# A change to a kernel

A Trainium2 kernel in raw Bass. Each change is traced through the code before it is run; then its result is given, and at the end why.

## The inputs

From the reference program:

~~~python
kernel_name = 'mk_conv_preact_d4_conv_nchw16_r2_52a106'
~~~

The reference program's inputs, by name, type and shape:

~~~text
x: float32 [8, 16, 64, 64]
L0_conv_W: float32 [4, 4, 48, 48, 3, 3]
L0_conv_b: float32 [4, 4, 48]
L1_conv_weight: float32 [16, 16, 3, 3]
L2_conv_base_weight: float32 [16, 16, 9, 9]
L2_conv_spline_weight: float32 [16, 16, 9, 9, 8]
L2_conv_spline_scaler: float32 [16, 16, 9, 9]
L2_conv_bias_weight: float32 [16]
L3_conv_combinator: float32 [16, 144]
L3_conv_bias: float32 [16]
~~~

## The kernel

This version passes the check below. Parts that the changes do not touch are left out, as marked.

~~~python
from contextlib import ExitStack
import numpy as np
import concourse.bass as bass
from concourse import mybir
P = 128
C = 16
YI = 8
YB = 8
WD = 64
PW = WD + 2
PIX = YB * WD
B = 8
CB_COLUMNS = 48
OUT_SPLIT = 4
KAN_AFTER = 4
RING = 4
HALVES = 2
NB = B // HALVES
HALO = 2 * C
K3 = 3
NG = 3
KC = K3 * C
TAP_BLOCKS = 9
TRIPLE = 3
CHUNKS = TRIPLE + 1
MAIN_TILES = 27
TILES = 36
FSLOTS = 8
BASES = 8
NJ = 2
FEATS = BASES + 1
HALO_FEATS = 3
EDGE_TILES = 2 * HALO_FEATS
RING2 = 6
RIGHT, UP, DOWN = range(3)
GN_EPS = 1e-5
class Count:
    def __init__(self):
        self.base, self.n = 0, 0
    def next(self):
        self.n += 1
        return self.base + self.n
    def enter(self, base):
        self.base, self.n = base, 0
def lattice():
    cells = []
    for col in range(4):
# ... lines 48 to 65 left out
def halo_tiles(ins):
    return 1 if len(ins) == NG else len(ins)
def halo_dmas(ins):
    return 2 * NG if len(ins) == NG else 2 * K3
def build(nc, x, l0w, l0b, l1w, l2base, l2spline, l2scale, l2bias, l3w, l3bias, consts, out):
    F32, F32R = mybir.dt.float32, mybir.dt.float32r
    ALU, ACT = mybir.AluOpType, mybir.ActivationFunctionType
    cells = lattice()
    NC = len(cells)
    tiles_before, outs_before, chunks_before, halo_before = [0], [0], [0], [0]
# ... lines 76 to 80 left out
    TH, OH, CH, HH = tiles_before[-1], outs_before[-1], chunks_before[-1], halo_before[-1]
    assert CH % 2 == 0
    T_AT = [HALVES * TH, HALVES * TH + 2 * B, HALVES * TH + 2 * B + EDGE_TILES + FEATS * B]
    O_AT = {1: HALVES * OH, 3: HALVES * OH + B}
    C_AT = [HALVES * CH, HALVES * CH + CHUNKS, HALVES * CH + 2 * CHUNKS]
    ORDER = [("rows", 0), ("rows", 1)]
    for b in range(B):
        ORDER += [("halo", b)] + ([("rows", b + 2)] if b + 2 < B else [])
    ORDER_AT = {tile: n + 1 for n, tile in enumerate(ORDER)}
    FILL_AT = [HALVES * NC, HALVES * NC + 1, HALVES * NC + 2]
    ctx = ExitStack()
    with ctx:
        def sb(name, shape, dt=F32):
            return ctx.enter_context(nc.sbuf_tensor(name, shape, dt))
        def sem(name):
            return ctx.enter_context(nc.semaphore(name))
        X = sb("X", [P, B, PIX])
        S = sb("S", [P, 7, NB, YB, PW])
        F = sb("F", [P, FSLOTS, 2, YB, PW], F32R)
        W = sb("W", [P, 2, 2, TILES, P], F32R)
        HS = sb("HS", [3 * HALO, 4, YB, PW])
        RAW = sb("RAW", [NG * C, NG * C * 9])
        RAWR = sb("RAWR", [NG * C, TAP_BLOCKS, KC])
        WT = sb("WT", [KC, 2, TAP_BLOCKS * NG * C], F32R)
        SEL = sb("SEL", [KC, TRIPLE * P + NG * 3 * HALO], F32R)
        RAW_ONE = [sb(f"RAW_ONE{i}", [C, C * 9]) for i in range(2)]
        KAN = sb("KAN", [P, FEATS * K3, KC])
        G = sb("G", [P, P])
        CB = sb("CB", [P, CB_COLUMNS])
        IDF = sb("IDF", [NG * C, NG * C])
        BN_IN = sb("BN_IN", [NG * C, C])
        BN_REP = sb("BN_REP", [NG * C, YI, C])
        BIAS = sb("BIAS", [P, NG * C])
        OB_IN = sb("OB_IN", [2, C])
        OB_REP = sb("OB_REP", [2, YI, C])
        OB = sb("OB", [P, 2])
        STATS = sb("STATS", [P, B, 6])
        MV = sb("MV", [P, B, 2])
        GM = sb("GM", [P, B, 2])
        NV = sb("NV", [P, B])
        VE = sb("VE", [P, B])
        MASK = CB[:, BASES + 3:BASES + 5]
        BAND = CB[:, BASES + 5:BASES + 5 + YI]
        OWN = CB[:, BASES + 5 + YI:BASES + 5 + 2 * YI]
        REP = CB[:, BASES + 5 + 2 * YI:BASES + 5 + 2 * YI + C]
        NHALF = sb("NHALF", [P, B])
        RS = sb("RS", [P, B])
        NBI = sb("NBI", [P, B])
        flat = S[:, :, :, :, :].rearrange("p a b y w -> p (a b y w)")
        TS = YB * PW
        def carve(k, rows=YB):
            at = int((NB + k) * TS)
            return flat[:, at:at + rows * PW].rearrange("p (y w) -> p y w", w=PW)
        NS1 = [carve(10 + r * (YB + 2) / YB, YB + 2) for r in range(RING)]
        H1 = [carve(6 + r) for r in range(RING)]
        NS = [carve(4), carve(5)]
        NS3 = NS + [carve(1), carve(2)]
        ZERO = carve(0)
        UA = [carve(6 + i) for i in range(3)]
        TA = [carve(9 + i) for i in range(3)]
        TB = [carve(12 + i) for i in range(3)]
        A2 = [carve(15 + i) for i in range(3)]
        B2 = [carve(18 + i) for i in range(3)]
        FT = [carve(21 + i) for i in range(3)]
        assert NB + 24 <= 7 * NB
        PB = [ctx.enter_context(nc.psum_tensor(f"PB{i}", [P, 512], F32)) for i in range(8)]
        OUT_BANK = PB[0:3]
        BUILD_HI, BUILD_LO = PB[3:5], PB[5:7]
        TR_BANK = PB[7]
        RUN = (YB - 1) * PW
        image_tiles = [len(ins) + halo_tiles(ins) for _, ins, _ in cells]
        STAT_BANK = PB[2]
        SEL_IN = flat[0:KC, 3 * NB * TS:3 * NB * TS + TRIPLE * P + NG * 3 * HALO]
        x_loaded = [sem(f"x_loaded{h}") for h in range(HALVES)]
        x_loaded_pool = [sem(f"x_loaded_pool{h}") for h in range(HALVES)]
        single_loaded = sem("single_loaded")
        halo_rows = [sem(f"halo_rows{r}") for r in range(RING2)]
        ring_loaded = [sem(f"ring_loaded{r}") for r in range(RING)]
        const_loaded = sem("const_loaded")
        taps_loaded = sem("taps_loaded")
        kan_loaded = sem("kan_loaded")
        kan_chunk = sem("kan_chunk")
        pool_step = sem("pool_step")
        halo_loaded = [sem("halo_loaded0"), sem("halo_loaded1")]
        w_clear = sem("w_clear")
        hs_clear = sem("hs_clear")
# ... lines 167 to 179 left out
        dve_step = sem("dve_step")
        act_step = sem("act_step")
        hi_ready = sem("hi_ready")
        lo_ready = sem("lo_ready")
        out_done = sem("out_done")
        evac_done = sem("evac_done")
        tile_used = sem("tile_used")
        added = sem("added")
# ... lines 188 to 196 left out
        basis_u = sem("basis_u")
        basis_a = sem("basis_a")
        basis_b = sem("basis_b")
        basis_b3 = sem("basis_b3")
        feat_ready = sem("feat_ready")
        passed = {name: sem("passed_" + name) for name in ("sp", "pe", "dve", "pool")}
        scratch_clear = sem("scratch_clear")
# ... lines 204 to 207 left out
        XV = X[:, :, :].rearrange("p b (y x) -> p b y x", x=WD)
        SV = S[:, :, :, :, 1:WD + 1]
        SF = S[:, :, :, :, :].rearrange("p s b y w -> p s b (y w)")
        HF = HS[:, :, :, :].rearrange("p a y w -> p a (y w)")
        def ximg(b):
            return X[:, bass.ds(b, 1), :].rearrange("p a (y x) -> p (a y) x", x=WD)
        def ximg_flat(b):
            return X[:, bass.ds(b, 1), :].rearrange("p a n -> p (a n)")
        CHUNKS_AT = [(0,), (1,), (2, 3), ()]
        TURN_AT = 2
        def out_bank(outs, o, b):
            return OUT_BANK[o] if len(outs) > 1 else OUT_BANK[b % 2]
        def flat2(a):
            return a.rearrange("p y w -> p (y w)")
        def pass_wait(eng, counter):
            eng.sem_inc(counter, 1)
        def at_half(h, per, n):
            return n if h is None else h * per + n
        PAIR = 2 * FEATS
        ENTRIES = [(par, t) for par in range(2) for t in range(FEATS)]
        EDGES = [(par, FEATS + t) for par in range(2) for t in range(HALO_FEATS)]
        BASES_PER_PAIR = 2 * BASES
        PER = FEATS + 3
        FEAT_LAG, HI_LAG, LO_LAG = 2, 3, 4
        TAIL_AT, UPDATE2_AT, TAIL2_AT, UPDATE_AT = 2, 7, 11, 16
        def image_slice(b):
            return slice(b, b + 1) if isinstance(b, int) else bass.ds(b, 1)
        def sections(eng, lag):
            yield True, 0, range(-EDGE_TILES, PAIR)
            with eng.Fori(1, B // 2) as i:
                yield False, i, range(PAIR)
            if lag:
                yield False, B // 2, range(lag)
        def entry(first, q):
            return EDGES[q + EDGE_TILES] if first and q < 0 else ENTRIES[q % PAIR]
        def bases_to(q):
            tiles = range(0, q + 1) if q >= 0 else range(q + 1, 0)
            n = sum(1 for k in tiles if ENTRIES[k % PAIR][1] < BASES)
            return n if q >= 0 else -n
        def edge_bases_to(q):
            return q + 1
        def basis_count(first, i, q):
            return i * BASES_PER_PAIR + (EDGE_TILES + (edge_bases_to(q) if first and q < 0 else bases_to(q)))
        def tile_count(i, q):
            return i * PAIR + (EDGE_TILES + q + 1)
        SPARE = W[0:3 * HALO, 0, :, K3 * NG:MAIN_TILES, :].rearrange("p a t m -> p a (t m)")
        def halo_tile(par, t):
            if par == 0 or t == 0:
                k = t if par == 0 else HALO_FEATS
                return SPARE[:, :, k * TS:(k + 1) * TS]
            return F[0:3 * HALO, RING2 + t - 1].rearrange("p a y w -> p a (y w)")
        def tile_part(first, q, part):
            par, t = entry(first, q)
            if t >= FEATS:
                return halo_tile(par, t - FEATS)[:, part].rearrange("p (y w) -> p y w", w=PW)
            return F[:, q % RING2, part]
        def basis_parts(t):
            return P if t < BASES else (0, 3 * HALO, 3 * HALO, 2 * HALO)[t - BASES]
        LINKS_PER_IMAGE = 5
        PAIR_LINKS = PAIR + 2 * LINKS_PER_IMAGE
        KAN_COLUMNS = FEATS * K3 * C
        def chunk_source(bank, chunk, columns):
            rows, n = (P, columns) if chunk < TRIPLE else (3 * HALO, columns // K3)
            return bank[0:rows, 0:n].rearrange("p (t c) -> p t c", c=C)
        def chunk_parts(part, parity, chunk, n_tiles):
            if chunk < TRIPLE:
                return [(W[:, parity, part, 0:n_tiles, j * C:(j + 1) * C], BAND[:, j:j + 1])
                        for j in range(chunk, YI, TRIPLE)]
            return [(W[0:3 * HALO, parity, part, MAIN_TILES:MAIN_TILES + n_tiles, j * C:(j + 1) * C],
                     MASK[0:3 * HALO, side:side + 1]) for side, j in ((0, 0), (1, YI - 1))]
        CELL_COLUMNS = [len(ins) * K3 * NG * C for _, ins, _ in cells]
        CELL_COLUMNS.append(K3 * NG * C)
        @block.sync
        def _(sp):
# ... lines 282 to 287 left out
            def wait_both(sem_a, a, sem_b, b):
                sp.wait_ge(sem_a, a)
                pass_wait(sp, passed["sp"])
                sp.wait_ge(sem_b, b)
                pass_wait(sp, passed["sp"])
            def load_taps(k):
                sp.dma_start(RAW[:, :], l0w[k // 4, k % 4].rearrange("o i k d -> o (i k d)"))\
                  .then_inc(taps_loaded, 16)
# ... lines 296 to 298 left out
            with sp.Fori(0, HALVES) as h:
                for k, (_, ins, outs) in enumerate(cells):
                    for b in range(NB):
# ... lines 302 to 306 left out
                        if b >= 2:
                            wait_both(written, n, lo_ready, h * TH + (tiles_before[k] + (b - 1) * image_tiles[k]))
                        elif k:
                            before = tiles_before[k] - (1 - b) * image_tiles[k - 1]
                            wait_both(written, n, lo_ready, h * TH + before)
                        else:
                            sp.wait_ge(written, n)
                        if len(ins) == NG:
                            for g, s in enumerate(ins):
# ... lines 316 to 318 left out
                                sp.dma_start(HF[bot:bot + C, par * 2, 0:RUN],
                                             SF[0:C, s, b, PW:YB * PW]).then_inc(halo_loaded[par], 16)
                        else:
                            slots = slice(ins[0], ins[-1] + 1, max(ins[-1] - ins[0], 1))
# ... lines 323 to 329 left out
                        if b == 0:
                            sp.wait_ge(taps_ready, h * NC + (k + 2))
                            pass_wait(sp, passed["sp"])
                            load_taps((k + 2) % NC)
            def halo_block(blk, r):
                src = flat2(NS1[r] if blk == 1 else NS3[r])
                dst = flat2(H1[r]) if blk == 1 else HF[:, r]
                for g in range(K3):
                    top, bot = HALO * g, HALO * g + C
                    if blk == 1:
                        n = YB * PW - 2
                        pieces = ((dst[top:top + C, 1:1 + n], src[P - C:P, g:g + n]),
                                  (dst[bot:bot + C, 1:1 + n], src[0:C, 2 * PW + g:2 * PW + g + n]))
                    else:
                        n = RUN - 2
                        pieces = ((dst[top:top + C, PW + 1:PW + 1 + n], src[P - C:P, g:g + n]),
                                  (dst[bot:bot + C, 1:1 + n], src[0:C, PW + g:PW + g + n]))
                    for to, source in pieces:
                        sp.dma_start(to, source).then_inc(ring_loaded[r], 16)
            ov = out.rearrange("b c (yb yi) w -> b yi c yb w", yi=YI)
            for b in range(B):
                sp.wait_ge(xn_ready, B + b + 1)
                if b >= RING:
                    sp.wait_ge(lo_ready, T_AT[0] + ORDER_AT["halo", b - RING])
                halo_block(1, b % RING)
            for first, i, tiles in sections(sp, 0):
                for q in tiles:
                    if q < 0:
                        continue
                    par, t = ENTRIES[q]
                    sp.wait_ge(lo_ready, T_AT[1] + tile_count(i, q))
                    pass_wait(sp, passed["sp"])
                    if not first:
                        sp.wait_ge(tile_used, i * (2 * PER) + ((par - 2) * PER + FEATS + t // HALO_FEATS + 1))
                        pass_wait(sp, passed["sp"])
                    src = F[:, q % RING2].rearrange("p a y w -> p a (y w)").bitcast(F32)
                    dst = halo_tile(par, t // HALO_FEATS).bitcast(F32)
                    top, bot = HALO * (t % HALO_FEATS), HALO * (t % HALO_FEATS) + C
                    sp.dma_start(dst[top:top + C, :, PW:YB * PW], src[P - C:P, :, 0:RUN])\
                      .then_inc(halo_rows[q % RING2], 16)
                    sp.dma_start(dst[bot:bot + C, :, 0:RUN], src[0:C, :, PW:YB * PW])\
                      .then_inc(halo_rows[q % RING2], 16)
            for b in range(B + 2):
                if b < B:
                    sp.wait_ge(xn_ready, 3 * B + b + 1)
                    sp.wait_ge(lo_ready, T_AT[2] + (ORDER_AT["halo", b - RING] if b >= RING else 0))
                    halo_block(3, b % RING)
                if b >= 2:
# ... lines 378 to 382 left out
        def _(pool):
# ... lines 384 to 393 left out
            def norm(cols, images, n):
                pool.wait_ge(nv_ready, n)
                pass_wait(pool, passed["pool"])
                pool.tensor_tensor(RS[:, images], VE[:, cols], NHALF[:, cols], ALU.pow).then_inc(pool_norm, 1)
                pool.wait_ge(pool_norm, n)
                pass_wait(pool, passed["pool"])
                pool.tensor_tensor(NBI[:, images], GM[:, cols, 0], RS[:, images], ALU.mult).then_inc(norm_ready, 1)
            def rearrange_taps(kind, n):
                if n:
# ... lines 403 to 425 left out
            SPL = flat[:, o0:o1].rearrange("o (j a n s) -> o j a n s", j=NJ, a=9, n=9)
            SPF = flat[:, o0:o1].rearrange("o (q s) -> o q s", s=BASES)
            SCL = flat[:, o1:o2]
            BAS = flat[:, o2:o3]
            BAV = BAS.rearrange("o (j a n) -> o j a n", j=NJ, a=9)
            SUM = SPF.rearrange("o (j a n) s -> o j a (n s)", j=NJ, a=9)
            TWO = flat[:, o3:o3 + FEATS * 9 * NJ].rearrange("o (q j) -> o q j", j=NJ)
            def load_kan():
                for g in range(C // NJ):
                    js, rows = slice(g * NJ, (g + 1) * NJ), slice(C * g, C * (g + 1))
                    pool.dma_start(flat[rows, o0:o1],
                                   l2spline[:, js].rearrange("o j a n s -> o (j a n s)")).then_inc(kan_loaded, 16)
                    pool.dma_start(SCL[rows], l2scale[:, js].rearrange("o j a n -> o (j a n)"))\
                        .then_inc(kan_loaded, 16)
                    pool.dma_start(BAS[rows], l2base[:, js].rearrange("o j a n -> o (j a n)")).then_inc(kan_loaded, 16)
            def kan_taps():
                pool.wait_ge(kan_loaded, 3 * 16 * (C // NJ))
                scl = SCL.rearrange("o (q s) -> o q s", s=1).broadcast_to([P, NJ * 81, BASES])
                pool.tensor_tensor(SPF, SPF, scl, ALU.mult).then_inc(pool_step, 1)
                steps = 1
                for a in range(1, 9):
                    pool.wait_ge(pool_step, steps)
                    pool.tensor_tensor(SUM[:, :, 0], SUM[:, :, 0], SUM[:, :, a], ALU.add).then_inc(pool_step, 1)
                    pool.tensor_tensor(BAV[:, :, 0], BAV[:, :, 0], BAV[:, :, a], ALU.add).then_inc(pool_step, 1)
                    steps += 2
                pool.wait_ge(pool_step, steps)
                n = BASES * 9
                for j in range(NJ):
                    dst = TWO[:, 0:n, j].rearrange("o (s d k) -> o s d k", s=BASES, d=K3)
                    src = SPL[:, j, 0].rearrange("o (k d) s -> o s d k", d=K3)
                    pool.tensor_scalar(dst, src, -1.0 / 6.0, None, ALU.mult)
                    dst = TWO[:, n:n + 9, j].rearrange("o (d k) -> o d k", d=K3)
                    last = pool.tensor_copy(dst, BAV[:, j, 0].rearrange("o (k d) -> o d k", d=K3))
                last.then_inc(pool_step, 1)
                pool.wait_ge(pool_step, steps + 1)
                kan = KAN[:, :, :].rearrange("o q (k c) -> o (q k) c", c=C)
                for g in range(C // NJ):
                    last = pool.tensor_scalar(kan[:, :, g * NJ:(g + 1) * NJ], TWO, OWN[:, g:g + 1], None, ALU.mult)
                last.then_inc(kan_chunk, 1)
# ... lines 465 to 472 left out
            for h in range(HALVES):
                for n in range(h * NC + 2, (h + 1) * NC + 2):
                    if n < HALVES * NC:
                        rearrange_taps("cell", n)
                    elif n == HALVES * NC:
                        rearrange_taps("circular", n)
                    if n == (HALVES - 1) * NC + last_reader + 3:
                        pool.wait_ge(evac_done, h * OH + outs_before[last_reader + 1])
                        load_kan()
                    if n == HALVES * NC:
                        kan_taps()
                with pool.Fori(0, NB // 2) as i:
                    for par in range(2):
                        norm(slice(par, par + 1), bass.ds(i * 2 + (h * NB + par), 1), i * 2 + (h * NB + par + 2))
            rearrange_taps("conv", FILL_AT[1])
            with pool.Fori(0, B // 2) as i:
                for par in range(2):
                    norm(slice(par, par + 1), bass.ds(i * 2 + par, 1), i * 2 + (2 + par + B))
            for first, i, tiles in sections(pool, TAIL2_AT + 3):
                for q in tiles:
                    if q == TAIL_AT + 2 and not first:
# ... lines 494 to 499 left out
                    pt, n = basis_parts(t), basis_count(first, i, q)
                    pool.wait_ge(basis_a, n)
                    pool.tensor_tensor(A2[q % 3][0:pt], A2[q % 3][0:pt], TA[q % 3][0:pt], ALU.mult)
                    pool.wait_ge(basis_b, n)
# ... lines 504 to 511 left out
        def basis_act(act, normalise):
            act.wait_ge(out_done, O_AT[3])
            for first, i, tiles in sections(act, HI_LAG):
                for e in tiles:
                    if not i is B // 2:
                        par, t = entry(first, e)
                        if t == 0:
                            if not first:
                                act.wait_ge(feat_ready, tile_count(i, (par - 1) * FEATS - 1))
                            normalise(NS[par][:, :, 1:WD + 1], i * 2 + par, i * 2 + (par + 2 + B)).then_inc(xn_ready, 1)
                            act.wait_ge(xn_ready, i * 2 + (2 * B + par + 1))
                        src, parts = (NS[par], P) if t < FEATS else (ZERO, 3 * HALO)
                        if not (first and e - 3 < -EDGE_TILES):
                            act.wait_ge(feat_ready, tile_count(i, e - 3))
                        u, tb, b2 = UA[e % 3], TB[e % 3], B2[e % 3]
                        pt = basis_parts(t)
                        if pt:
                            col = t if t < BASES else t - 1
                            last = act.activation(u[0:pt], src[0:pt], ACT.Abs, scale=2.5, bias=CB[0:pt, col:col + 1])
                        if pt < parts:
                            last = act.activation(u[pt:parts], src[pt:parts], ACT.Tanh, scale=0.5)
                        last.then_inc(basis_u, 1)
                        if pt:
                            n = basis_count(first, i, e)
                            act.wait_ge(basis_u, tile_count(i, e))
                            act.activation(tb[0:pt], u[0:pt], ACT.Relu, scale=-1.0, bias=1.0).then_inc(act_step, 1)
                    q = e - HI_LAG
                    if not (first and q < -EDGE_TILES):
                        t = entry(first, q)[1]
                        parts = P if t < FEATS else 3 * HALO
                        if t < FEATS and not (first and q < RING2):
                            k, use = q - RING2, q // RING2
                            act.wait_ge(tile_used, i * (2 * PER) + (k // FEATS * PER + k % FEATS + 1))
                            act.wait_ge(halo_rows[q % RING2], i * (PAIR // RING2 * 32) + use * 32)
                        act.wait_ge(feat_ready, tile_count(i, q))
                        act.activation(tile_part(first, q, 0), FT[q % 3][0:parts], ACT.Copy).then_inc(hi_ready, 1)
                    if not i is B // 2 and pt:
                        act.wait_ge(act_step, n)
                        act.activation(b2[0:pt], tb[0:pt], ACT.Square).then_inc(basis_b, 1)
        @block.scalar
        def _(act):
# ... lines 553 to 566 left out
            def turned_hi_part(columns, n):
                act.wait_ge(turned, n)
                act.activation(WT[:, 0, 0:columns], TR_BANK[0:KC, 0:columns], ACT.Copy).then_inc(turned_hi, 1)
            def banded(columns, parity, h, at, chunks=range(CHUNKS)):
                for c in chunks:
                    act.wait_ge(chunk_hi, at_half(h, CH, at + c + 1))
                    src = chunk_source(BUILD_HI[(at + c) % 2], c, columns)
                    for dst, mask in chunk_parts(0, parity, c, src.shape[1]):
                        last = act.activation(dst, src, ACT.Copy, scale=mask)
                    last.then_inc(w_hi, 1)
            def normalise(dst, b, n):
                act.wait_ge(norm_ready, n)
                return act.activation(dst, ximg(b), ACT.Identity, bias=NBI[:, bass.ds(b, 1)],
                                      scale=RS[:, bass.ds(b, 1)])
            def split_hi(h, k, b):
# ... lines 582 to 585 left out
                else:
                    act.wait_ge(evac_done, h * OH + (outs_before[k - 1] + (b + 1) * len(cells[k - 1][2])))
                if b >= 2:
                    act.wait_ge(out_done, h * OH + (outs_before[k] + (b - 1) * len(cells[k][2])))
                elif k:
                    act.wait_ge(out_done, h * OH + (outs_before[k] - (1 - b) * len(cells[k - 1][2])))
                for g, s in enumerate(ins):
                    act.activation(F[:, par * 4 + g, 0, :, 1:WD + 1], SV[:, s, b], ACT.Copy)\
                       .then_inc(hi_ready, 1)
                n = len(ins)
                loads = halo_before[k] + (b // 2 + 1) * halo_dmas(ins) * 16
                act.wait_ge(halo_loaded[par], h * HH + loads)
                for t in range(halo_tiles(ins)):
                    act.activation(F[0:3 * HALO, par * 4 + n + t, 0, :, 1:WD + 1],
                                   HS[:, par * 2 + t, :, 1:WD + 1], ACT.Copy).then_inc(hi_ready, 1)
            act.wait_ge(f_clear, 1)
            act.wait_ge(w_clear, 1)
            turned_hi_part(CELL_COLUMNS[0], 1)
            banded(CELL_COLUMNS[0], 0, None, 0)
            with act.Fori(0, HALVES) as h:
# ... lines 606 to 609 left out
                for k, (cell, ins, outs) in enumerate(cells):
                    if k == 3:
                        act.wait_ge(slot_clear, 1)
                    for b in range(NB):
# ... lines 614 to 617 left out
                        for o, (group, slot) in enumerate(outs):
                            act.wait_ge(out_done, h * OH + (outs_before[k] + b * len(outs) + o + 1))
                            act.activation(SV[:, slot, b],
                                           out_bank(outs, o, b)[:, :].rearrange("p (y x) -> p y x", x=WD), ACT.Relu,
                                           bias=BIAS[:, cell * NG + group:cell * NG + group + 1])\
                               .then_inc(evac_done, 1)
                        banded(CELL_COLUMNS[k + 1], (k + 1) % 2, h, chunks_before[k + 1], CHUNKS_AT[b])
                        if b == TURN_AT and k + 2 <= NC:
                            turned_hi_part(CELL_COLUMNS[k + 2], h * NC + (k + 3))
            def split_rows(blk, b):
                r = b % RING
                dst = NS1[r] if blk == 1 else NS3[r]
                if blk == 3 and b < RING:
                    act.wait_ge(tile_used, PER * B)
                else:
                    act.wait_ge(out_done, O_AT[blk] + max(b - RING + 1, 0))
                rows = slice(1, YB + 1) if blk == 1 else slice(0, YB)
                last = normalise(dst[:, rows, 1:WD + 1], b, b + (2 + (blk - 1) * B))
                if blk == 1:
                    for col, src in ((0, WD - 1), (WD + 1, 0)):
                        last = act.activation(dst[:, rows, col:col + 1], ximg(b)[:, :, src:src + 1], ACT.Identity,
                                              bias=NBI[:, bass.ds(b, 1)], scale=RS[:, bass.ds(b, 1)])
                    last.then_inc(columns_round, 1)
                    act.wait_ge(columns_round, b + 1)
                    for row, src in ((0, YB), (YB + 1, 1)):
                        last = act.activation(dst[:, row:row + 1], dst[:, src:src + 1], ACT.Copy)
                last.then_inc(xn_ready, 1)
                act.wait_ge(xn_ready, b + (blk * B + 1))
                act.activation(F[:, r * 2, 0], dst[:, rows], ACT.Copy).then_inc(hi_ready, 1)
            def split_halo(blk, b):
                r = b % RING
                halo = H1[r] if blk == 1 else HS[:, r]
                act.wait_ge(ring_loaded[r], (b // RING + (0 if blk == 1 else B // RING) + 1) * (2 * K3 * 16))
                act.activation(F[0:3 * HALO, r * 2 + 1, 0, :, 1:WD + 1], halo[0:3 * HALO, :, 1:WD + 1], ACT.Copy)\
                   .then_inc(hi_ready, 1)
            act.wait_ge(scratch_clear, 1)
            for tile, b in ORDER:
                split_rows(1, b) if tile == "rows" else split_halo(1, b)
                if (tile, b) == ORDER[KAN_AFTER]:
                    turned_hi_part(KAN_COLUMNS, FILL_AT[1] + 1)
                    banded(KAN_COLUMNS, 1, None, C_AT[1])
                    turned_hi_part(CELL_COLUMNS[NC], FILL_AT[2] + 1)
            banded(CELL_COLUMNS[NC], 0, None, C_AT[2])
            basis_act(act, normalise)
            for tile, b in ORDER:
                split_rows(3, b) if tile == "rows" else split_halo(3, b)
        @block.vector
        def _(dve):
# ... lines 666 to 679 left out
            for b in range(B):
# ... lines 681 to 683 left out
                last = nc.vector.bn_stats(STATS[:, b], X[:, b])
            last.then_inc(dve_step, 1)
            dve.wait_ge(dve_step, steps.next())
            for b in range(B):
                last = nc.vector.bn_aggr(MV[:, b], STATS[:, b])
            last.then_inc(dve_step, 1)
            dve.wait_ge(dve_step, steps.next())
            def squares(cols):
                m, v = MV[:, cols, 0], MV[:, cols, 1]
                nc.vector.tensor_tensor(NV[:, cols], m, m, ALU.mult).then_inc(dve_step, 1)
                dve.wait_ge(dve_step, steps.next())
                nc.vector.scalar_tensor_tensor(v, v, GN_EPS, NV[:, cols], ALU.add, ALU.add).then_inc(mv_ready, 1)
            def group_stats(cols, n):
                dve.wait_ge(group_ready, n)
                g = GM[:, cols, :].rearrange("p b a -> p (b a)")
                nc.vector.tensor_scalar(g, STAT_BANK[:, 2 * cols.start:2 * cols.stop], -1.0, None, ALU.mult)\
                    .then_inc(dve_step, 1)
                dve.wait_ge(dve_step, steps.next())
                m, v = GM[:, cols, 0], GM[:, cols, 1]
                nc.vector.tensor_tensor(NV[:, cols], m, m, ALU.mult).then_inc(dve_step, 1)
                dve.wait_ge(dve_step, steps.next())
                nc.vector.scalar_tensor_tensor(VE[:, cols], NV[:, cols], -1.0, v, ALU.mult, ALU.subtract)\
                    .then_inc(nv_ready, 1)
            def image_stats(b, par):
                nc.vector.bn_stats(STATS[:, par], ximg_flat(b)).then_inc(dve_step, 1)
                dve.wait_ge(dve_step, steps.next())
                pass_wait(dve, passed["dve"])
                nc.vector.bn_aggr(MV[:, par], STATS[:, par]).then_inc(dve_step, 1)
                dve.wait_ge(dve_step, steps.next())
                squares(slice(par, par + 1))
            squares(slice(0, B))
# ... lines 715 to 718 left out
            def turned_lo_part(columns, n):
                dve.wait_ge(turned_hi, n)
                nc.vector.tensor_tensor(WT[:, 1, 0:columns], TR_BANK[0:KC, 0:columns],
                                        WT[:, 0, 0:columns].bitcast(F32), ALU.subtract).then_inc(turned_lo, 1)
            def banded(columns, parity, h, at, chunks=range(CHUNKS)):
                for c in chunks:
                    dve.wait_ge(chunk_lo, at_half(h, CH, at + c + 1))
                    src = chunk_source(BUILD_LO[(at + c) % 2], c, columns)
                    for dst, mask in chunk_parts(1, parity, c, src.shape[1]):
                        last = nc.vector.tensor_scalar(dst, src, mask, None, ALU.mult)
                    last.then_inc(w_lo, 1)
            def split_lo(h, k, b):
# ... lines 731 to 733 left out
                for g, s in enumerate(ins):
                    dve.wait_ge(hi_ready, h * TH + (at + g + 1))
                    nc.vector.tensor_tensor(F[:, par * 4 + g, 1, :, 1:WD + 1], SV[:, s, b],
                                            F[:, par * 4 + g, 0, :, 1:WD + 1].bitcast(F32), ALU.subtract)\
                        .then_inc(lo_ready, 1)
                for t in range(halo_tiles(ins)):
                    slot = par * 4 + n + t
                    dve.wait_ge(hi_ready, h * TH + (at + n + t + 1))
                    nc.vector.tensor_tensor(F[0:3 * HALO, slot, 1, :, 1:WD + 1], HS[:, par * 2 + t, :, 1:WD + 1],
                                            F[0:3 * HALO, slot, 0, :, 1:WD + 1].bitcast(F32), ALU.subtract)\
                        .then_inc(lo_ready, 1)
            def tail(b, par, blk):
                dve.wait_ge(norm_ready, b + (1 + blk * B))
                group_stats(slice(par, par + 1), b + (2 + blk * B))
# ... lines 748 to 751 left out
            with dve.Fori(0, HALVES) as h:
# ... lines 753 to 755 left out
                for k, (cell, ins, outs) in enumerate(cells):
                    for b in range(NB):
# ... lines 758 to 764 left out
                        if k == NC - 1:
                            img = h * NB + b
                            dve.wait_ge(evac_done, h * OH + (outs_before[k] + b + 1))
                            nc.vector.tensor_tensor(ximg(img), ximg(img), SV[:, outs[0][1], b], ALU.add)\
                                .then_inc(added, 1)
                            dve.wait_ge(added, img + 1)
                            pass_wait(dve, passed["dve"])
                            image_stats(img, b % 2)
                            if b:
                                tail(h * NB + (b - 1), (b - 1) % 2, 0)
                tail(h * NB + (NB - 1), (NB - 1) % 2, 0)
                assert steps.n == half_links
            steps.enter(links0 + HALVES * half_links)
            for image in NS3:
                for col in (0, WD + 1):
                    nc.vector.memset(image[:, :, col:col + 1], 0.0)
            last = nc.vector.memset(ZERO, 0.0)
            last.then_inc(scratch_clear, 1)
            def split_rows(blk, b):
                r = b % RING
                src = NS1[r][:, 1:YB + 1] if blk == 1 else NS3[r]
                dve.wait_ge(hi_ready, T_AT[blk - 1] + ORDER_AT["rows", b])
                nc.vector.tensor_tensor(F[:, r * 2, 1], src, F[:, r * 2, 0].bitcast(F32), ALU.subtract)\
                    .then_inc(lo_ready, 1)
            def split_halo(blk, b):
                r = b % RING
                halo = H1[r] if blk == 1 else HS[:, r]
                dve.wait_ge(hi_ready, T_AT[blk - 1] + ORDER_AT["halo", b])
                nc.vector.tensor_tensor(F[0:3 * HALO, r * 2 + 1, 1, :, 1:WD + 1], halo[0:3 * HALO, :, 1:WD + 1],
                                        F[0:3 * HALO, r * 2 + 1, 0, :, 1:WD + 1].bitcast(F32), ALU.subtract)\
                    .then_inc(lo_ready, 1)
            def update(blk, b, par):
                if blk == 2:
                    dve.wait_ge(tile_used, b * PER + PER)
                else:
                    dve.wait_ge(out_done, b + (O_AT[blk] + 1))
                psum, ximage = OUT_BANK[par][:, :], ximg_flat(b)
                if blk == 1:
                    nc.vector.tensor_tensor(ximage, psum, ximage, ALU.add).then_inc(added, 1)
                elif blk == 2:
                    nc.vector.scalar_tensor_tensor(ximage, psum, OB[:, 0:1], ximage, ALU.add, ALU.add)\
                        .then_inc(added, 1)
                else:
                    nc.vector.scalar_tensor_tensor(ximage, psum, OB[:, 1:2], ximage, ALU.add, ALU.add)\
                        .then_inc(out_staged, 1)
                if blk < 3:
                    dve.wait_ge(added, b + (blk * B + 1))
                    pass_wait(dve, passed["dve"])
                    image_stats(b, par)
# ... lines 814 to 831 left out
            for first, i, tiles in sections(dve, TAIL2_AT + 1):
# ... lines 833 to 835 left out
                    steps.enter((i - 1) * PAIR_LINKS + links2)
                last_section = i is B // 2
                for e in tiles:
                    if not last_section:
                        t = entry(first, e)[1]
                        pt = basis_parts(t)
                        parts = P if t < FEATS else 3 * HALO
                        u, a, a2 = UA[e % 3], TA[e % 3], A2[e % 3]
                        dve.wait_ge(basis_u, tile_count(i, e))
                        if pt:
                            last = nc.vector.tensor_scalar(a[0:pt], u[0:pt], 2.0, 2.0, ALU.min, ALU.subtract)
                        if pt < parts:
                            last = nc.vector.tensor_scalar(a[pt:parts], u[pt:parts], 0.5, 0.5, ALU.mult, ALU.add)
                        last.then_inc(dve_step, 1)
                    q = e - LO_LAG
                    if not (first and q < -EDGE_TILES) and not (last_section and q >= 0):
                        parts = P if entry(first, q)[1] < FEATS else 3 * HALO
                        dve.wait_ge(feat_ready, tile_count(i, q))
                        dve.wait_ge(hi_ready, T_AT[1] + tile_count(i, q))
                        nc.vector.tensor_tensor(tile_part(first, q, 1), FT[q % 3][0:parts],
                                                tile_part(first, q, 0).bitcast(F32), ALU.subtract)\
                            .then_inc(lo_ready, 1)
                    if not last_section:
                        dve.wait_ge(dve_step, steps.next())
                        if pt:
                            nc.vector.tensor_tensor(a2[0:pt], a[0:pt], a[0:pt], ALU.mult).then_inc(basis_a, 1)
                    q = e - FEAT_LAG
                    if not (first and q < -EDGE_TILES) and not (last_section and q >= 0):
                        par, t = entry(first, q)
                        pt = basis_parts(t)
                        parts, src = (P, NS[par]) if t < FEATS else (3 * HALO, ZERO)
                        if last_section:
                            dve.wait_ge(lo_ready, T_AT[1] + tile_count(i, q - 3))
                        if pt < parts:
                            last = nc.vector.tensor_tensor(FT[q % 3][pt:parts], TA[q % 3][pt:parts], src[pt:parts],
                                                           ALU.mult)
                        if pt:
                            dve.wait_ge(basis_b3, basis_count(first, i, q))
                            last = nc.vector.scalar_tensor_tensor(
                                flat2(FT[q % 3])[0:pt], flat2(TB[q % 3])[0:pt], 4.0, flat2(A2[q % 3])[0:pt],
                                ALU.mult, ALU.add)
                        last.then_inc(feat_ready, 1)
                    if not first and e == TAIL_AT:
                        tail(i * 2 - 2, 0, 2)
                    if not first and e == UPDATE2_AT:
                        update(2, i * 2 - 1, 1)
                    if not first and e == TAIL2_AT:
                        tail(i * 2 - 1, 1, 2)
                    if e == UPDATE_AT:
                        update(2, i * 2, 0)
                if not first and not last_section:
                    assert steps.n == PAIR_LINKS
# ... lines 888 to 896 left out
        def _(pe):
# ... lines 898 to 906 left out
            def group_means(par, n):
                pe.wait_ge(nv_ready, n - 1)
                pe.wait_ge(mv_ready, n)
                nc.tensor.matmul(STAT_BANK[:, 2 * par:2 * par + 2], G[:, :], MV[:, par, :],
                                 start=True, stop=True).then_inc(group_ready, 1)
            def turn_taps(src, co, columns):
                for q in range(columns // co):
                    lhs, rhs = (src[0:co, q, :], IDF[0:co, 0:co]) if src is RAWR else (src[:, q, :], REP)
                    last = nc.tensor.matmul(TR_BANK[0:KC, q * co:(q + 1) * co], lhs, rhs, start=True, stop=True)
                last.then_inc(turned, 1)
            def turn_cell(k, h, n):
                pe.wait_ge(taps_ready, at_half(h, NC, n))
                pass_wait(pe, passed["pe"])
                turn_taps(RAWR, NG * C, CELL_COLUMNS[k])
            def halo_taps(columns, part, g, kan):
                if kan:
                    return WT[:, part, :].rearrange("k (t g n) -> k g t n", t=K3, g=K3)[:, g]
                n = K3 * NG * C
                if columns == NG * n:
                    return WT[:, part, g * n:(g + 1) * n]
                return WT[:, part, :].rearrange("k (i d o) -> k d i o", i=NG, d=K3)[:, g, 0:columns // n]
# ... lines 928 to 946 left out
            ALL_DX = range(K3)
            PRODUCTS = ((0, 0), (0, 1), (1, 0))
            def convolve(bank, parity, terms, open_, close):
                todo = [(tile + i * step, slot, rows, dx, wp, fp) for tile, step, slot, rows, shifts in terms
                        for i, dx in enumerate(shifts) for wp, fp in PRODUCTS]
                for n, (tile, slot, rows, dx, wp, fp) in enumerate(todo):
                    if isinstance(slot, int):
                        moving = F[0:rows, slot, fp]
                    else:
                        moving = slot[:, fp].rearrange("p (y w) -> p y w", w=PW)
                    last = nc.tensor.matmul(bank[:, :].rearrange("p (y x) -> p y x", x=WD),
                                            W[0:rows, parity, wp, tile, :], moving[:, :, dx:dx + WD],
                                            start=open_ and n == 0, stop=close and n == len(todo) - 1)
                return last
            def cell_step(h, k, b, par):
                _, ins, outs = cells[k]
                n, m = len(ins), len(outs)
                if par == 0:
                    pe.wait_ge(w_hi, h * CH + chunks_before[k + 1])
                    pe.wait_ge(w_lo, h * CH + chunks_before[k + 1])
                    if k:
                        pe.wait_ge(evac_done, h * OH + outs_before[k])
                at = b * image_tiles[k] + (tiles_before[k] + image_tiles[k])
                pe.wait_ge(hi_ready, h * TH + at)
                pe.wait_ge(lo_ready, h * TH + at)
                for o, (group, _) in enumerate(outs):
                    if m > 1:
                        if not (k == 0 and isinstance(b, int) and b == 0):
                            pe.wait_ge(evac_done, h * OH + (b * m + (outs_before[k] - m + o + 1)))
                    elif not (k == 0 and isinstance(b, int) and b < 2):
                        pe.wait_ge(evac_done, h * OH + (b + (outs_before[k] - 1)))
                    terms = [(g * K3 * NG + group, NG, par * 4 + g, P, ALL_DX) for g in range(n)]
                    if n == NG:
# ... lines 980 to 1000 left out
            def block_step(blk, b):
                par, slot = b % 2, b % RING * 2
                pe.wait_ge(hi_ready, T_AT[blk - 1] + ORDER_AT["halo", b])
                pe.wait_ge(lo_ready, T_AT[blk - 1] + ORDER_AT["halo", b])
                convolve(OUT_BANK[par], 0, [(0, NG, slot, P, ALL_DX), (MAIN_TILES, 0, slot + 1, 3 * HALO, (1,))],
                         True, True).then_inc(out_done, 1)
# ... lines 1007 to 1054 left out
_INS = ["x", "L0_conv_W", "L0_conv_b", "L1_conv_weight", "L2_conv_base_weight", "L2_conv_spline_weight",
# ... lines 1056 to 1086 left out
def kernel(**inputs):
# ... lines 1088 to 1091 left out
    for name in _INS:
        a = np.ascontiguousarray(inputs[name])
        arrays[f"in_{name}"] = a
        args.append(nc.dram_tensor(f"in_{name}", a.shape, mybir.dt.from_np(a.dtype), kind="ExternalInput").ap())
    consts = shape_constants()
    arrays["in_consts"] = consts
    args.append(nc.dram_tensor("in_consts", consts.shape, mybir.dt.float32, kind="ExternalInput").ap())
    out = nc.dram_tensor("out_0", (B, C, YI * YB, WD), mybir.dt.float32, kind="ExternalOutput").ap()
# ... lines 1100 to 1103 left out
~~~

## The check

Each version is built for the chip and then run in the instruction-level simulator with its race detector on. The run must end, and the outputs must be finite and agree with the reference within bounds. A version can fail by a data race, a semaphore race, a deadlock, NaN or inf, wrong values, a read of memory that it has not written, or a refusal by the build. The simulator fills memory that was never written with NaN and refuses most reads of bytes that still belong to an earlier tile.

## Change 1, to the kernel above

~~~diff
--- before.py
+++ after.py
@@ -30,7 +30,7 @@
 NJ = 2
 FEATS = BASES + 1
 HALO_FEATS = 3
-EDGE_TILES = 2 * HALO_FEATS
+EDGE_TILES = HALO_FEATS
 RING2 = 6
 RIGHT, UP, DOWN = range(3)
 GN_EPS = 1e-5
@@ -131,7 +131,7 @@
         def carve(k, rows=YB):
             at = int((NB + k) * TS)
             return flat[:, at:at + rows * PW].rearrange("p (y w) -> p y w", w=PW)
-        NS1 = [carve(10 + r * (YB + 2) / YB, YB + 2) for r in range(RING)]
+        NS1 = [carve(15 + r * (YB + 2) / YB, YB + 2) for r in range(RING)]
         H1 = [carve(6 + r) for r in range(RING)]
         NS = [carve(4), carve(5)]
         NS3 = NS + [carve(1), carve(2)]
@@ -154,6 +154,7 @@
         x_loaded = [sem(f"x_loaded{h}") for h in range(HALVES)]
         x_loaded_pool = [sem(f"x_loaded_pool{h}") for h in range(HALVES)]
         single_loaded = sem("single_loaded")
+        edges_copied = sem("edges_copied")
         halo_rows = [sem(f"halo_rows{r}") for r in range(RING2)]
         ring_loaded = [sem(f"ring_loaded{r}") for r in range(RING)]
         const_loaded = sem("const_loaded")
@@ -225,7 +226,7 @@
             return n if h is None else h * per + n
         PAIR = 2 * FEATS
         ENTRIES = [(par, t) for par in range(2) for t in range(FEATS)]
-        EDGES = [(par, FEATS + t) for par in range(2) for t in range(HALO_FEATS)]
+        EDGES = [(par, FEATS + t) for par in range(1) for t in range(HALO_FEATS)]
         BASES_PER_PAIR = 2 * BASES
         PER = FEATS + 3
         FEAT_LAG, HI_LAG, LO_LAG = 2, 3, 4
@@ -352,6 +353,10 @@
                 if b >= RING:
                     sp.wait_ge(lo_ready, T_AT[0] + ORDER_AT["halo", b - RING])
                 halo_block(1, b % RING)
+            sp.wait_ge(lo_ready, T_AT[1] + EDGE_TILES)
+            for t in range(HALO_FEATS):
+                sp.dma_start(halo_tile(1, t).bitcast(F32), halo_tile(0, t).bitcast(F32)).then_inc(edges_copied, 16)
+            sp.wait_ge(edges_copied, 16 * HALO_FEATS)
             for first, i, tiles in sections(sp, 0):
                 for q in tiles:
                     if q < 0:
@@ -481,6 +486,11 @@
                         load_kan()
                     if n == HALVES * NC:
                         kan_taps()
+                        pool.wait_ge(evac_done, h * OH + outs_before[NC - 1])
+                        for image in NS3:
+                            for col in (0, WD + 1):
+                                pool.memset(image[:, :, col:col + 1], 0.0)
+                        pool.memset(ZERO, 0.0).then_inc(scratch_clear, 1)
                 with pool.Fori(0, NB // 2) as i:
                     for par in range(2):
                         norm(slice(par, par + 1), bass.ds(i * 2 + (h * NB + par), 1), i * 2 + (h * NB + par + 2))
@@ -521,7 +531,9 @@
                             normalise(NS[par][:, :, 1:WD + 1], i * 2 + par, i * 2 + (par + 2 + B)).then_inc(xn_ready, 1)
                             act.wait_ge(xn_ready, i * 2 + (2 * B + par + 1))
                         src, parts = (NS[par], P) if t < FEATS else (ZERO, 3 * HALO)
-                        if not (first and e - 3 < -EDGE_TILES):
+                        if not (first and e - 4 < -EDGE_TILES):
+                            act.wait_ge(feat_ready, tile_count(i, e - 4))
+                        elif e - 3 == -EDGE_TILES:
                             act.wait_ge(feat_ready, tile_count(i, e - 3))
                         u, tb, b2 = UA[e % 3], TB[e % 3], B2[e % 3]
                         pt = basis_parts(t)
@@ -534,6 +546,8 @@
                         if pt:
                             n = basis_count(first, i, e)
                             act.wait_ge(basis_u, tile_count(i, e))
+                            if not (first and e - 3 < -EDGE_TILES):
+                                act.wait_ge(feat_ready, tile_count(i, e - 3))
                             act.activation(tb[0:pt], u[0:pt], ACT.Relu, scale=-1.0, bias=1.0).then_inc(act_step, 1)
                     q = e - HI_LAG
                     if not (first and q < -EDGE_TILES):
@@ -627,10 +641,18 @@
             def split_rows(blk, b):
                 r = b % RING
                 dst = NS1[r] if blk == 1 else NS3[r]
-                if blk == 3 and b < RING:
-                    act.wait_ge(tile_used, PER * B)
+                if b >= RING:
+                    act.wait_ge(out_done, O_AT[blk] + b - RING + 1)
+                elif blk == 1:
+                    act.wait_ge(out_done, O_AT[1] - (1 if b < RING // 2 else 0))
                 else:
-                    act.wait_ge(out_done, O_AT[blk] + max(b - RING + 1, 0))
+                    for slot in (2 * r, 2 * r + 1):
+                        if slot < RING2:
+                            last_use = PAIR - RING2 + slot
+                            act.wait_ge(tile_used, (B - 1) * PER + last_use % FEATS + 1)
+                            act.wait_ge(halo_rows[slot], B // 2 * PAIR // RING2 * 32)
+                        else:
+                            act.wait_ge(tile_used, B * PER)
                 rows = slice(1, YB + 1) if blk == 1 else slice(0, YB)
                 last = normalise(dst[:, rows, 1:WD + 1], b, b + (2 + (blk - 1) * B))
                 if blk == 1:
@@ -651,6 +673,7 @@
                 act.activation(F[0:3 * HALO, r * 2 + 1, 0, :, 1:WD + 1], halo[0:3 * HALO, :, 1:WD + 1], ACT.Copy)\
                    .then_inc(hi_ready, 1)
             act.wait_ge(scratch_clear, 1)
+            act.wait_ge(added, B - 2)
             for tile, b in ORDER:
                 split_rows(1, b) if tile == "rows" else split_halo(1, b)
                 if (tile, b) == ORDER[KAN_AFTER]:
@@ -775,11 +798,6 @@
                 tail(h * NB + (NB - 1), (NB - 1) % 2, 0)
                 assert steps.n == half_links
             steps.enter(links0 + HALVES * half_links)
-            for image in NS3:
-                for col in (0, WD + 1):
-                    nc.vector.memset(image[:, :, col:col + 1], 0.0)
-            last = nc.vector.memset(ZERO, 0.0)
-            last.then_inc(scratch_clear, 1)
             def split_rows(blk, b):
                 r = b % RING
                 src = NS1[r][:, 1:YB + 1] if blk == 1 else NS3[r]
~~~

### Trace

1. Hunks in order.
   - `EDGE_TILES` goes 6 to 3, and `EDGES` covers `par` 0 only. This shifts `T_AT[2]`, `tile_count` and `basis_count`.
   - `NS1` moves from `carve(10...)` to `carve(15...)`.
   - New semaphore `edges_copied`. SP copies `halo_tile(0,t)` to `halo_tile(1,t)`.
   - The memsets of `NS3` columns and `ZERO` move from DVE to Pool, after `kan_taps`.
   - ACT `basis_act`: the wait ahead of `u` drops to tile e-4. The e-3 wait moves ahead of the Relu into `tb`.
   - ACT `split_rows`: new slot waits, plus `act.wait_ge(added, B - 2)`.

2. Do the counts agree after 6 becomes 3? Edge tiles are q=-3,-2,-1 with t=9,10,11. `basis_parts` gives 96, 96, 64, so each increments the basis counters. `tile_count(0,-3)` = 1, `tile_count(0,17)` = 21, and the total is 3+72 = 75, matching `T_AT[2]-T_AT[1]`. `basis_count(True,0,-1)` = 3 and `basis_count(True,0,0)` = 4. The counts agree.

3. The SP copy. `halo_tile(1,0)` is SPARE block k=3, and (1,1) and (1,2) are F slots 6 and 7. Source and destination are [96,2,528], bitcast to F32. SPARE has 18*128 = 2304 columns and needs 4*528 = 2112. SP waits `lo_ready >= T_AT[1]+3`. DVE waited on `hi_ready` before each of those writes, so both parts of the source exist.
   Could block 1 still be reading F 6 and 7? `basis_act` starts with `act.wait_ge(out_done, O_AT[3])`, which is all eight block-1 images, and the edge tiles follow it.
   Could the row DMAs overlap the copy? `sp.wait_ge(edges_copied, 48)` stands before them. The Trainium skill's page on DMA says the full increment means the data has landed. The `par` 1 rows are therefore issued after the copy. PE's wait for those rows is in lines left out.

4. Pool's memsets. They wait `evac_done` for every cell before the last in half 1, and write S units 4, 5, 6, 8, 9 (`NB+k`). Whether the last cell uses those units depends on `lattice`, which is left out. Memset on SBUF is legal for Pool. ACT waits `scratch_clear`, whose increment follows `kan_taps` on Pool. The later readers of `ZERO` and the `NS` edge columns follow ACT. Nothing printed makes a cycle: the awaited evacuations need no later Pool work.

5. `NS1` now covers units 19 to 24, shared with A2 and B2 (19 to 24). Those are first written in the basis phase, after `out_done >= O_AT[3]`. `added >= 6` orders the adds of images 0 to 5 before block 1. The last two adds read the last cell's output slot in images 2 and 3; its number is left out. H1 covers units 10 to 13, and old `NS1` covered 14 to 19.

6. Block-1 slot waits. For b=0,1 the wait is one output short of the end, but ACT itself waited every `out_done` to evacuate. Slots 0 to 7 are free.

7. Block-3 slot waits. Slot 0: `last_use` = 12, t=3, so `tile_used >= 84+4`; slot 5: q=17, t=8, `>= 84+9`. `halo_rows` target is 4*18//6*32 = 384, which is 12 uses at 32. Slots 6 and 7 wait for 96. `NS[1]` is last read by DVE for q=17, and ACT has waited `feat_ready` for q=17 in its last section. These waits hold.

8. `basis_act`, UA. Does `feat_ready` of e-4 free UA[e%3]? DVE makes feature e-4 at its trip e-2. It read u of e-3 at trip e-3 and waited `dve_step` there. ACT's own Relu read is covered by `act_step`. At e=0 in the first section the `elif` waits count 1, later than the read of u(-3). UA is ordered, and TB and B2 are still behind e-3.

9. TA: what did the old wait order besides UA? DVE writes `a` = TA[e%3] directly after `basis_u` of e. Previously `basis_u(e)` implied `feat_ready(e-3)`; now it implies only e-4.
   - Pool's read of TA(e-3): DVE waited `basis_b3` of e-3 at trip e-1, and the `A2 * TA` product precedes the Pool step that follows it. That is ordered, as far as the printed lines show.
   - DVE's own read: `FT[q % 3][pt:parts], TA[q % 3][pt:parts], src[pt:parts]` runs where pt < parts, namely t=8 (whole tile) and edge t=11 (rows 64 to 95).

10. By hand for q=8: DVE trip 10 reads TA[2] and increments `feat_ready` to 12. Trip 11 waits `basis_u(11)`, then `tensor_scalar` writes TA[2]. ACT at e=11 waited `tile_count(0,7)` = 11; at e=10 its Relu and its hi copy (q=7) also waited 11. So no wait proves that the read at count 12 has finished. No `dve_step` wait lies between: trip 10's came before the read, and trip 11's comes after the write. `TAIL2_AT` work at e=11 also comes after. The same holds for q=-1 against e=2, and for q=17 against e=2 of the next pair.

11. Does queue order on DVE suffice for this write-after-read? The Trainium skill's page on the Vector engine says the flush between operations is a start-to-start gap and no visibility fence. Its measured failures are read-after-write; it does not say how a write after a read is judged. The kernel itself guards such a pair. In the last section, where `dve_step` waits are missing, DVE waits on its own `lo_ready` for q-3 solely before overwriting FT, which it had read itself. Elsewhere a later `dve_step` wait covers FT and A2. TA is now the printed exception.

12. Ranking: counts, copy and slot waits close. `lattice` leaves the memset and the `NS1` move unproved but not contradicted. The relaxed `feat_ready` wait leaves a certain pair on DVE over TA, the t=8 or t=11 feature read and the next `tensor_scalar` write, ordered by queue position alone. The forecast is a reported data race there, with a pass possible if queue order is accepted for write-after-read.

Verdict before the run: it fails with a data race (chance of passing: 46 in 100).

### Result

The version failed with a data race.

~~~text
RaceCondition: Single-core race (core 0)
WRITE(S) without proper synchronization with prior op READ(S) which is DVE instruction #1046, but this WRITE is only synchronized with DVE instructions through #1043.
Prior Instruction I-6291 : DVE TensorTensor out=[dt.float32@S_set+960432:[[14784, 32], [1, 528]]] in=[dt.float32@S_set+954096:[[14784, 32], [1, 528]], dt.float32@S_set+948288:[[14784, 32], [1, 528]]] op=AluOpType.mult 
Current Instruction I-6295 : DVE TensorScalarPtr wait:S[basis_u]>=6 out=[dt.float32@S_set+7920:[[14784, 128], [1, 528]]] in=[dt.float32@S_set+6336:[[14784, 128], [1, 528]], 2, 2] op0=AluOpType.min reverse0=False op1=AluOpType.subtract reverse1=False apply_transpose=False is_tensor_scalar_addr=False is_scalar_tensor_tensor=False is_tensor_tensor_scan=False negate_second_output=False  update:S[dve_step]++1
~~~

## Trying a fix

Steps 9 and 10 found it: I-6291 is q=-1's `FT` product, its 32 rows read from `TA[2]`; I-6295, waiting `basis_u` >= 6, is e=2's overwrite. DVE must wait on `feat_ready` of e-3 before writing `TA`, leaving ACT's earlier `u` step alone.

~~~diff
--- before.py
+++ after.py
@@ -860,4 +860,6 @@
                         parts = P if t < FEATS else 3 * HALO
                         u, a, a2 = UA[e % 3], TA[e % 3], A2[e % 3]
+                        if not (first and e - 3 < -EDGE_TILES):
+                            dve.wait_ge(feat_ready, tile_count(i, e - 3))
                         dve.wait_ge(basis_u, tile_count(i, e))
                         if pt:
~~~

Feature e-3 is issued in DVE's trip e-1, so the new wait can always be met, and it covers both the t=11 and the t=8 reads before `TA` is overwritten. No counter changes, and `steps` is untouched. The remaining risk is a second race that the first one hid, likely in the left-out Pool lines or the early block-3 slot writes; the printed waits there close. Chance of passing: 85 in 100.

The patched version passed the check.

The run confirms the cause: the race is gone and the build passes, though the patched version was not run on a chip. The patch cures the fault with a real wait on DVE and keeps ACT's earlier `u` step. Only a tile e whose tile e-3 is t = 8 or t = 11 needs it. For the rest it only adds order.

## Why change 1 failed

The deciding rule comes from the message: a later DVE write needs a wait, or an explicit drain, that covers an earlier DVE read of the same bytes. Before the change, ACT's `tile_count(i, e - 3)` wait ahead of `u` gave it through `basis_u`.

For the reported pair likely only the checker objects. The `scalar_tensor_tensor` between them starts in another quadrant, and the Trainium skill's Vector engine page models it as held until earlier Vector work has finished. The t = 8 pair has no such instruction.

The trace in hindsight. Steps 9 and 10 decided it, and they hold: the pair that step 10 names for q = -1 is the reported one.

Step 5 is false in "`NS1` now covers units 19 to 24" and "old `NS1` covered 14 to 19". Four buffers of 1.25 units are five units: 19 to 23, formerly 14 to 18. The forecast does not rest on it.

The result settles step 11's doubt: the checker does not accept queue position for a DVE write after a DVE read. Steps 4 and 5 rested in part on `lattice`, which is left out. The patched version passed with those lines unaltered.

To carry over. When a cross-engine wait is relaxed to free one buffer, list every other buffer whose reuse it ordered through the semaphore it leads to. Include the earlier reads made by the engine that waits on that semaphore, here DVE, whose reads this checker does not order before its own later writes by queue position.
